# A change to a kernel

A Trainium2 kernel in raw Bass. Each change is traced through the code before it is run; then its result is given, and at the end why.

## The inputs

The reference program's inputs, by name, type and shape:

~~~text
L0_attn_x: float32 [16, 512, 256]
L0_attn_qkv_w: float32 [256, 768]
L0_attn_qkv_b: float32 [768]
L0_attn_rq_w: float32 [256, 64]
L0_attn_rq_b: float32 [64]
L0_attn_rkv_w: float32 [256, 128]
L0_attn_rkv_b: float32 [128]
L0_attn_rout_w: float32 [64, 256]
L0_attn_rout_b: float32 [256]
L0_attn_out_w: float32 [256, 256]
L0_attn_out_b: float32 [256]
L0_attn_gl_w: float32 [16, 1]
L0_attn_gr_w: float32 [16, 1]
L0_ffn_gate_w: float32 [8, 256]
L0_ffn_w_gate: float32 [8, 256, 352]
L0_ffn_w_up: float32 [8, 256, 352]
L0_ffn_w_down: float32 [8, 352, 256]
L0_ffn_sw_gate: float32 [256, 704]
L0_ffn_sw_up: float32 [256, 704]
L0_ffn_sw_down: float32 [704, 256]
~~~

## The kernel

This version passes the check below. Parts that the changes do not touch are left out, as marked.

~~~python
import concourse.bass as bass
from concourse import mybir
from contextlib import ExitStack
from math import prod
class Steps:
    def __init__(self, sem, per, before=0):
        self.sem, self.per, self.before, self.at, self.done = sem, per, before, 0, None
    def begin(self, seq):
        self.seq, self.at = seq, 0
    def next(self):
        self.at += 1
        return self.sem, self.before + self.seq * self.per + self.at
    def end(self):
        assert self.at == self.per, (self.at, self.per)
class Banks:
    def __init__(self, uses, full, free, late=(), seqs=None):
# ... lines 17 to 23 left out
    def free(self, name):
        return self.frees[self.bank(name)]
# ... lines 26 to 40 left out
    def read(self, seq, name):
        b, k = self.where[name]
        return self.frees[b], self.count(seq, b, k + 1)
# ... lines 44 to 46 left out
    def filled(self, seq, name):
        b, k = self.where[name]
        return self.fulls[b], self.count(seq, b, k + 1)
class Rounds:
# ... lines 51 to 57 left out
    def free(self, name):
        return self.frees[self.bank(name)]
# ... lines 60 to 67 left out
    def read(self, seq, name):
        return self.free(name), self.count(seq, name, 1)
    def filled(self, seq, name):
        return self.full(name), self.count(seq, name, 1)
def sandwich_kernel(nc, x, qkv_w, qkv_b, rq_w, rq_b, rkv_w, rkv_b, rout_w, rout_b, out_w, out_b, gl_w, gr_w,
# ... lines 73 to 75 left out
    P = 128
    SEQS, S, D = x.shape
    T = S // P
    C = D // P
    HEADS, HD = 16, D // 16
    G, HG = 4, 4
    PAD = P // HG
# ... lines 83 to 86 left out
    E, F = w_gate.shape[0], w_gate.shape[2]
    FS = sw_gate.shape[1]
# ... lines 89 to 99 left out
    ROUTE_STEPS, END_STEPS, WEIGHT_STEPS, LAST_STEPS = 20, 25, 15, 17
    xn2_dram = nc.dram_tensor("xn2_scratch", (SEQS, S, D), f32, kind="Internal").ap()
    with ExitStack() as ctx:
        def sem(name):
            return ctx.enter_context(nc.semaphore(name))
# ... lines 105 to 107 left out
        psum = banks + [ctx.enter_context(nc.psum_tensor(f"bank{b}", [P, 512], f32)) for b in range(4, 8)]
        ident = ctx.enter_context(nc.sbuf_tensor("ident", [P, P], f32))
        HALF = SEQS // 2
# ... lines 111 to 114 left out
        FCS = -(-FS // P)
# ... lines 116 to 119 left out
        CHUNKS = E * C
# ... lines 121 to 123 left out
        def sb(name, shape, dt=f32):
            return phase.enter_context(nc.sbuf_tensor(name, shape, dt))
# ... lines 126 to 146 left out
        wsd_h = sb("wsd_h", [P, FCS, D], f32r)
        wsd_l = sb("wsd_l", [P, FCS, D], f32r)
# ... lines 149 to 154 left out
        h_l = sb("h_l", [P, 2, S], f32r)
        rt = sb("rt", [P, 8, T, E])
# ... lines 157 to 163 stand in the diff
        base_p = sb("base_p", [P, E + 1])
        falling = sb("falling", [P, E])
        wgu_h = sb("wgu_h", [P, E * C, 2, F], f32r)
        wgu_l = sb("wgu_l", [P, E * C, 2, F], f32r)
# ... lines 168 to 173 left out
        SHORT = words(arena, rT_h, rT_l, h_f, h_h, h_l, rt, rt1, pos, pos_f, wr, before, all_ones, base, base_p, falling)
# ... lines 175 to 182 left out
        reserve("gate_and_up", words(wgu_h, wgu_l))
# ... lines 184 to 195 left out
        assert words(s_y, sT_h, sT_l, s_f, s_h, s_l) <= words(wgu_h, wgu_l)
# ... lines 197 to 205 left out
        wsd_f = raw[:, C * 2 * FS:C * 2 * FS + FCS * D].rearrange("p (n d) -> p n d", d=D)
        wd_f = raw.rearrange("p (n x d) -> p n x d", n=FCE, x=E)
        rows_b = arena[:, 0:2 * T * D].rearrange("p (u t d) -> p u t d", u=2, d=D)
        probs, picked = (rows_a[:, 1, 2 * k:2 * k + 2, :].rearrange("p t d -> p (t d)").rearrange("p (n x) -> p n x", x=E) for k in range(2))
        logits_read = lg_all[:, :, :].rearrange("p n x -> p (n x)")
# ... lines 211 to 216 stand in the diff
        with attention:
            def sb(name, shape, dt=f32):
                return attention.enter_context(nc.sbuf_tensor(name, shape, dt))
            kS = sb("kS", [P, 2, HEADS // 2, S], f32r)
            qS = sb("qS", [P, 2, HEADS // 2, S], f32r)
            v_sb = sb("v_sb", [P, 2, T, HEADS, PAD])
# ... lines 223 to 324 left out
            def at(i, n):
                return i == n
# ... lines 327 to 361 left out
            ffn_zeroed, ffn_consts, down_in = sem("ffn_zeroed"), sem("ffn_consts"), sem("down_in")
            router_in, shared_high, shared_split = sem("router_in"), sem("shared_high"), sem("shared_split")
            piece_in = [sem("pieces_gate_up_in"), sem("pieces_down_in")]
            stage_in, chunk_high, stage_split = sem("stage_in"), sem("chunk_high"), sem("stage_split")
            counted, table_ready, spare_ready = sem("counted"), sem("table_ready"), sem("spare_ready")
            spare_cleared, spare_zeroed = sem("spare_cleared"), sem("spare_zeroed")
# ... lines 368 to 373 stand in the diff
            step_route, step_end, step_weight = sem("step_route"), sem("step_end"), sem("step_weight")
            index_ready, exp_ready, weights_known = sem("index_ready"), sem("exp_ready"), sem("weights_known")
            small = Rounds([["xT0b", "lgb", "xT0a", "lga"], ["rkb", "xT1b", "rka", "xT1a"]],
                           {"xT0b": 0, "lgb": 0, "xT0a": 0, "lga": 0, "rkb": 1, "rka": 1, "xT1b": 0, "xT1a": 0},
                           HALF, [sem("small_full0"), sem("small_full1")], [sem("small_free0"), sem("small_free1")])
            SM = [psum[6], psum[7]]
            again = Rounds([["x0"], ["x1"]], {"x0": 0, "x1": 0}, HALF, [sem("again_full0"), sem("again_full1")],
                           [sem("again_free0"), sem("again_free1")])
            gates2 = Banks([[f"g{n}" for n in range(0, FCS, 2)], [f"g{n}" for n in range(1, FCS, 2)]],
                           [sem("gate_full0"), sem("gate_full1")], [sem("gate_free0"), sem("gate_free1")])
            ys = Banks([["y0"], ["y1"]], [h_used, h_used], [sem("ys_free0"), sem("ys_free1")])
            YB = [psum[4], psum[5]]
            def small_bank(name, m):
                opening = {"xT0b": 0, "lgb": 0, "xT1b": 1, "xT0a": 2, "xT1a": 3}
                return psum[opening[name]] if m == 0 and name in opening else SM[small.bank(name)]
            def reached(eng, s, value):
                if value > 0:
                    eng.wait_ge(s, value)
            def sequence_of(kind, m):
                return m if kind == "a" else HALF + m
            def item_of(kind, m):
                return 2 * m + (0 if kind == "b" else 1)
            def exact(e, out_, lh, ll, rh, rl, first, last):
                e.matmul(out_, lh, rh, start=first, stop=False, skip_group_check=True)
                e.matmul(out_, lh, rl, start=False, stop=False, skip_group_check=True)
                return e.matmul(out_, ll, rh, start=False, stop=last, skip_group_check=True)
            def part_of(n):
                return slice(0, P) if n < FCS - 1 else slice(P - fs[n], P)
            def gate_up(pe, i, n, rT_h, rT_l):
                reached(pe, *gates2.drained(i, f"g{n}"))
                reached(pe, h_ready, FCS * i + n - 1)
# ... lines 405 to 410 left out
            def shared_down(pe, i, n, h_h, h_l):
                r = part_of(n)
                pe.wait_ge(hl_ready, FCS * i + n + 1)
                if n == 0:
                    for name in ("y0", "y1"):
                        reached(pe, *ys.drained(i, name))
# ... lines 417 to 426 left out
            def gate_silu(act, i, n, h_f):
                act.wait_ge(*gates2.filled(i, f"g{n}"))
                reached(act, hl_ready, FCS * i + n - 1)
                nc.scalar.activation(h_f[part_of(n), n % 2, :], psum[n % 2][0:fs[n], :], ACT.Silu).then_inc(gates2.free(f"g{n}"), 1)
            def hidden_high(act, i, n, h_f, h_h):
                r = part_of(n)
                act.wait_ge(h_ready, FCS * i + n + 1)
                reached(act, h_used, FCS * i + n - 1)
                nc.scalar.activation(h_h[r, n % 2, :], h_f[r, n % 2, :], ACT.Copy).then_inc(hh_ready, 1)
            def shared_result(act, i, n, y_of):
                act.wait_ge(h_used, FCS * (i + 1))
                nc.scalar.activation(y_of(n), YB[n][:, :], ACT.Copy).then_inc(ys.free(f"y{n}"), 1)
            def hidden(dve, i, n, h_f):
                r = part_of(n)
                dve.wait_ge(*gates2.read(i, f"g{n}"))
# ... lines 442 to 444 left out
            def hidden_low(dve, i, n, h_f, h_h, h_l):
                r = part_of(n)
                dve.wait_ge(hh_ready, FCS * i + n + 1)
# ... lines 448 to 457 left out
            for n in range(FCS):
                for r in ((part_of(n),) if n < FCS - 1 else (slice(0, P // 2), slice(P // 2, P))):
# ... lines 460 to 462 left out
            def turn_rows(pe, kind, m):
# ... lines 464 to 466 left out
                for c in range(C):
                    name = f"xT{c}{kind}"
                    reached(pe, *small.drained(m, name))
                    for t in range(T):
                        op = nc.tensor.matmul(small_bank(name, m)[:, t * P:(t + 1) * P], items[kind][:, m % 2, t, c * P:(c + 1) * P], ident[:, :],
                                      start=True, stop=True, is_transpose=True)
                    op.then_inc(small.full(name), 1)
            def logits(pe, kind, m):
                if m >= HALF:
                    return
                name = f"lg{kind}"
                for c in range(C):
                    if kind == "a":
                        pe.wait_ge(copied_a, C * m + c + 1)
# ... lines 481 to 491 stand in the diff
                if kind == "a":
                    act.wait_ge(*small.filled(m, "lgb"))
                elif m > 0:
                    act.wait_ge(*small.filled(m - 1, "lga"))
                for c in range(C):
                    name = f"xT{c}{kind}"
                    act.wait_ge(*small.filled(m, name))
                    op = nc.scalar.activation(rF[:, c, :], small_bank(name, m)[:, :], ACT.Copy)
                    op.then_inc(small.free(name) if kind == "b" else copied_a, 1)
            def rows_high(act, m):
                if m >= HALF:
                    return
                for c in range(C):
                    nc.scalar.activation(rT_h[:, c, :], small_bank(f"xT{c}a", m)[:, :], ACT.Copy).then_inc(xh2_ready, 1)
            route, ending = Steps(step_route, ROUTE_STEPS), Steps(step_end, END_STEPS)
# ... lines 507 to 515 left out
            L, eq, key, oh1, rest, oh2, both, cpre = (rt[:, k, :, :] for k in range(8))
            def largest(dve, scores_, m, k, oh):
                step_on(dve, route, nc.vector.tensor_reduce(m, scores_, AX.X, ALU.max))
                step_on(dve, route, nc.vector.tensor_tensor(eq, scores_, over_e(m), ALU.is_equal))
                step_on(dve, route, nc.vector.tensor_tensor(key, eq, over_t(falling[:, :]), ALU.mult))
                step_on(dve, route, nc.vector.tensor_reduce(k, key, AX.X, ALU.max))
                step_on(dve, route, nc.vector.tensor_tensor(oh, key, over_e(k), ALU.is_equal))
# ... lines 523 to 536 stand in the diff
                if m >= HALF:
                    return
                for c in range(C):
                    name = f"xT{c}a"
                    dve.wait_ge(xh2_ready, C * m + c + 1)
                    nc.vector.tensor_tensor(rT_l[:, c, :], small_bank(name, m)[:, :], rT_h[:, c, :].bitcast(f32),
                                    ALU.subtract).then_inc(small.free(name), 1)
            def choose_second(dve, kind, m):
# ... lines 545 to 548 left out
                nc.vector.tensor_tensor(lg_all[:, tiles, :], L, over_e(m1), ALU.subtract)
                nc.vector.tensor_copy(oh_all[:, 0, tiles, :], oh1)
                nc.vector.tensor_copy(oh_all[:, 1, tiles, :], oh2)
                step_on(dve, route, nc.vector.tensor_tensor(both, oh1, oh2, ALU.add))
                step_on(dve, route, nc.vector.tensor_copy(cpre[:, 0, :], member[:, :]))
                for t in range(1, T):
                    step_on(dve, route, nc.vector.tensor_tensor(cpre[:, t, :], cpre[:, t - 1, :], both[:, t - 1, :], ALU.add))
                nc.vector.tensor_tensor(member[:, :], cpre[:, T - 1, :], both[:, T - 1, :], ALU.add).then_inc(member_ready, 1)
            def place(dve, kind, m):
# ... lines 558 to 560 left out
                dve.wait_ge(*small.filled(m, name))
                nc.vector.tensor_tensor(eq, SM[small.bank(name)][:, 0:T * E].rearrange("p (t x) -> p t x", t=T),
                                over_t(base[:, :]), ALU.add).then_inc(small.free(name), 1)
                dve.wait_ge(*small.read(m, name))
                for k, oh in ((0, oh1), (1, oh2)):
                    step_on(dve, route, nc.vector.tensor_tensor(key, oh, eq, ALU.mult))
                    step_on(dve, route, nc.vector.tensor_reduce(pos_f[:, :, k], key, AX.X, ALU.add))
                reached(dve, scattered[kind][m % 2], 16 * 2 * T * (m // 2))
                nc.vector.tensor_copy(pos_all[:, tiles, :], pos_f[:, :, :])
                nc.vector.tensor_copy(pos[:, slot, :, :], pos_f[:, :, :]).then_inc(pos_ready, 1)
                route.end()
            def routing_constants(dve):
                ending.begin(0)
# ... lines 574 to 580 left out
            def first_chunk(act, m, n):
                gate_silu(act, m, n, h_f)
                if n == 3:
                    rows_copy(act, "b", m + 1)
                if n == FCS - 1:
# ... lines 586 to 592 stand in the diff
                    act.wait_ge(piece_in[n > 0], 16 * (2 * C if n == 0 else FCS + 1))
                if n == 2 * C:
                    act.wait_ge(prob_used, UNITS * SEQS)
                nc.scalar.activation(hi, full, ACT.Copy).then_inc(shared_high, 1)
# ... lines 597 to 606 left out
            def load_rows(sp, kind, m):
                if m >= HALF:
                    return
                reached(sp, scattered[kind][m % 2], 16 * 2 * T * (m // 2))
                sp.dma_start(items[kind][:, m % 2, :, :], xn2_dram[sequence_of(kind, m)].rearrange("(t p) d -> p t d", p=P)
                             ).then_inc(rows_in[kind][m % 2], 16)
            def again_turn(pe, q):
                pe.wait_ge(rows_in["a"][q % 2], 16 * (HALF // 2 + q // 2 + 1))
                for c in range(C):
                    reached(pe, *again.drained(q, f"x{c}"))
                    for t in range(T):
                        op = nc.tensor.matmul(SM[c][:, t * P:(t + 1) * P], rows_a[:, q % 2, t, c * P:(c + 1) * P], ident[:, :],
                                              start=True, stop=True, is_transpose=True)
                    op.then_inc(again.full(f"x{c}"), 1)
            def again_high(act, q):
                for c in range(C):
                    act.wait_ge(*again.filled(q, f"x{c}"))
                    nc.scalar.activation(sT_h[:, c, :], SM[c][:, :], ACT.Copy).then_inc(xh2_ready, 1)
            def again_low(dve, q):
                for c in range(C):
                    dve.wait_ge(xh2_ready, C * (HALF + q) + c + 1)
                    nc.vector.tensor_tensor(sT_l[:, c, :], SM[c][:, :], sT_h[:, c, :].bitcast(f32),
                                            ALU.subtract).then_inc(again.free(f"x{c}"), 1)
            block = program.enter_context(nc.Block())
            @block.sync
            def _(sp):
# ... lines 633 to 637 left out
                def load_x(i):
                    if i > 0:
                        sp.wait_ge(*front.filled(i - 1, "xT1"))
                    sp.dma_start(x_in[:, :, :], x[i].rearrange("(t p) d -> p t d", p=P)).then_inc(x_loaded, 16)
                def spread_heads(i, buf, half):
# ... lines 643 to 646 left out
                    for j, name, dst, high, low in ((1, "k", kS, (0, 2), 1), (0, "q", qS, (0, 1), 2)):
# ... lines 648 to 653 left out
                        sp.wait_ge(*front.read(i, f"{name}{half}"))
# ... lines 655 to 681 left out
                    body(i, i % 2)
                for par in range(2):
# ... lines 684 to 692 stand in the diff
                load_rows(sp, "a", 0)
                for full, src in shared_loads[2 * C:]:
# ... lines 695 to 701 left out
            def _(pool_):
                e = nc.gpsimd
                for tile in (x_res, bqk, brq, brk, latT, rv_mask, wrout, v_sb, rkD, ident):
# ... lines 705 to 707 left out
                pool_.wait_ge(zeroed, 1)
# ... lines 709 to 712 left out
                for n, part in enumerate(parts):
                    e.memset(part, 1.0).then_inc(zeroed, 1)
                    pool_.wait_ge(zeroed, n + 2)
# ... lines 716 to 719 left out
                pool_.wait_ge(consts, 1)
                e.affine_select(out=ident[:, :], in_=ident[:, :], compare_op=ALU.not_equal, fill=1.0, base=0,
# ... lines 722 to 732 left out
                pool_.wait_ge(consts, 2)
# ... lines 734 to 737 left out
                def inverse_root(k, i):
                    pool_.wait_ge(var_ready[k], i + 1)
                    e.tensor_tensor(rstd[:, k, :], var[:, k, :], power[:, :], ALU.pow).then_inc(rstd_ready[k], 1)
                def select(i, u):
                    b = u % T
                    for hp in range(2):
                        pool_.wait_ge(*keyed.read(i, f"T{u}{hp}"))
# ... lines 745 to 752 left out
                def weigh_latents(i, n):
                    if n == 0:
                        pool_.wait_ge(lat_inverse, i + 1)
# ... lines 756 to 758 left out
                def latent_keys(i):
                    pool_.wait_ge(*front.read(i, "rkv"))
                    if i > 0:
                        pool_.wait_ge(*front.filled(i - 1, "ls1"))
                    e.tensor_tensor(rkD[0:LAT, :, :], rk_mask[0:LAT, :, :], rk_t[0:LAT, :].unsqueeze(1).to_broadcast([LAT, LH, LAT]),
                                    ALU.mult).then_inc(keys_ready, 1)
                def latent_values(i):
                    if i > 0:
                        pool_.wait_ge(*front.filled(i - 1, "lo"))
                    e.tensor_tensor(rvD[:, :, :], rv_mask[:, :, :], rv_t[:, :].unsqueeze(1).to_broadcast([P, 2, LAT]),
                                    ALU.mult).then_inc(values_ready, 1)
                def weigh_remote(i, p):
                    if p == 0:
                        pool_.wait_ge(gate_known, i + 1)
# ... lines 773 to 776 left out
                def mix(i, p):
                    pool_.wait_ge(gated, 2 * i + p + 1)
                    pool_.wait_ge(remote_weighed, 2 * i + p + 1)
# ... lines 780 to 782 left out
                def constants():
                    pool_.wait_ge(prob_used, UNITS * SEQS)
# ... lines 785 to 791 stand in the diff
                    e.iota(iota_i[:, 1, 0:E], pattern=[[-1, E]], base=E, channel_multiplier=0)
                    e.iota(grid_i[:, 0:NBLK], pattern=[[1, NBLK]], base=0, channel_multiplier=0)
                    e.iota(grid_i[:, NBLK:], pattern=[[1, E]], base=0, channel_multiplier=0).then_inc(ffn_consts, 1)
                def body(i, buf):
                    prev, nxt = i - 1, i + 1
                    before, after = i - 2, i + 2
# ... lines 798 to 803 stand in the diff
                            constants()
                        if u == 4 and live(after):
# ... lines 806 to 821 left out
            def _(act):
                e = nc.scalar
                def minus_max(i, buf, g):
                    act.wait_ge(*front.filled(i, f"m{g}"))
                    act.wait_ge(max_placed[g], 16 * i)
                    e.activation(maxT[:, g, :], FB[front.bank(f"m{g}")][0:HG * T, 0:P], ACT.Copy,
                                 scale=-1.0).then_inc(front.free(f"m{g}"), 1)
                    act.wait_ge(*front.read(i, f"m{g}"))
# ... lines 830 to 839 left out
                def turned_x(i):
                    if i > 0:
                        act.wait_ge(*front.filled(i - 1, "q1"))
                    for c in range(C):
                        act.wait_ge(*front.filled(i, f"xT{c}"))
                        e.activation(xT_h[:, c, :], FB[front.bank(f"xT{c}")][:, :], ACT.Identity).then_inc(xTh_ready, 1)
                def pooled(i):
                    act.wait_ge(pool_done, i + 1)
                    if i > 0:
                        act.wait_ge(*front.filled(i - 1, "rkv"))
                    e.activation(pool2[:, :, :, :], pool[:, :, :].unsqueeze(2).to_broadcast([P, C, 2, LAT]), ACT.Copy,
                                 scale=1.0 / LC).then_inc(pool_ready, 1)
                def exps(i, u):
                    w = WIN if u % T < T - 1 else P
                    act.wait_ge(prob_used, max(UNITS * i + u - SLOTS + 1, 0))
                    for hp in range(2):
                        act.wait_ge(*keyed.filled(i, f"T{u}{hp}"))
# ... lines 857 to 859 left out
                def keep_pv(i, g):
                    act.wait_ge(prob_used, UNITS * i + T * (g + 1))
                    if i > 0:
                        act.wait_ge(*front.filled(i - 1, "a3"))
                    e.activation(pvT[:, g, :], PV[:, :], ACT.Copy).then_inc(pv_read, 1)
                def head_high(i, j, half):
                    name = "qk"[j] + str(half)
                    act.wait_ge(*front.filled(i, name))
# ... lines 868 to 870 left out
                def values(i, buf, t):
                    name = f"v{t}"
                    act.wait_ge(*front.filled(i, name))
                    e.activation(v_sb[:, buf, t, :, 0:VC], FB[front.bank(name)][:, 0:DA].rearrange("p (h w) -> p h w", w=VC),
                                 ACT.Copy).then_inc(front.free(name), 1)
                def keep_local(i, t):
                    act.wait_ge(*front.filled(i, f"a{t}"))
                    act.wait_ge(mixed_ready, 2 * i)
                    e.activation(loc[:, t, :, :], FB[front.bank(f"a{t}")][:, :].rearrange("p (n w) -> p n w", w=PAD)[:, :, 0:HD + 2],
                                 ACT.Copy).then_inc(front.free(f"a{t}"), 1)
                def keep_remote(i, t):
                    act.wait_ge(*front.filled(i, f"r{t}"))
                    act.wait_ge(mixed_ready, 2 * i)
                    if i > 0:
                        act.wait_ge(*front.filled(i - 1, "mix1"))
                    e.activation(rem[:, t, :], FB[front.bank(f"r{t}")][:, 0:DA], ACT.Copy).then_inc(front.free(f"r{t}"), 1)
# ... lines 887 to 889 left out
                def mix_high(i, p):
                    name = f"mix{p}"
                    act.wait_ge(*front.filled(i, name))
                    if i > 0:
                        act.wait_ge(*front.filled(i - 1, f"out{p}"))
                    e.activation(mixT_h[:, 2 * p:2 * p + 2, :, :].rearrange("p u c n -> p (u c n)"), FB[front.bank(name)][:, :],
                                 ACT.Copy).then_inc(mixTh_ready, 1)
                def keep_att(i, p):
                    name = f"out{p}"
                    act.wait_ge(*front.filled(i, name))
                    act.wait_ge(x1_ready, i)
                    e.activation(att[:, 2 * p:2 * p + 2, :].rearrange("p t d -> p (t d)"), FB[front.bank(name)][:, :],
                                 ACT.Copy).then_inc(front.free(name), 1)
                def latent_keys_values(i):
                    act.wait_ge(*front.filled(i, "rkv"))
# ... lines 905 to 908 left out
                    e.activation(rv_t[:, :], both[:, LAT:2 * LAT], ACT.Copy).then_inc(front.free("rkv"), 1)
                def latent_queries(i):
                    act.wait_ge(*front.filled(i, "rq"))
                    if i > 0:
                        act.wait_ge(*front.filled(i - 1, "ls1"))
                    e.activation(rqT[0:LAT, :], FB[front.bank("rq")][0:LAT, :], ACT.Identity,
                                 bias=brq[0:LAT, 0:1]).then_inc(front.free("rq"), 1)
                def latent_exp(i):
                    for n in range(2):
                        act.wait_ge(*front.read(i, f"ls{n}"))
                    e.activation(lat[:, :, :, :], lat[:, :, :, :], ACT.Exp, scale=SCALE).then_inc(lat_exp, 1)
                def turned_latents(i):
                    for hp in range(2):
                        act.wait_ge(*front.filled(i, f"lT{hp}"))
                    for hp in range(2):
                        e.activation(latpT[:, hp, :], FB[front.bank(f"lT{hp}")][:, :],
                                     ACT.Copy).then_inc(front.free(f"lT{hp}"), 1)
                def latent_out(i):
                    act.wait_ge(*front.filled(i, "lo"))
                    if i > 0:
                        act.wait_ge(*front.filled(i - 1, "r3"))
                    e.activation(latT[0:LAT, :], FB[front.bank("lo")][0:LAT, :],
                                 ACT.Copy).then_inc(front.free("lo"), 1)
                def body(i, buf):
                    prev, nxt = i - 1, i + 1
                    before, after = i - 2, i + 2
                    for u in range(UNITS):
# ... lines 936 to 977 left out
                                latent_queries(nxt)
                        if u == 7 and live(nxt):
# ... lines 980 to 985 stand in the diff
                            if live(nxt):
                                head_high(nxt, 0, 1)
                            if live(prev):
                                gate_exp(prev)
                        if at(i, SEQS) and u == 9:
# ... lines 991 to 1019 left out
                        if at(i, SEQS) and u == 15:
# ... lines 1021 to 1025 left out
                    body(i, i % 2)
                keep_att(SEQS - 1, 1)
                hidden_high(act, 0, 0, h_f, h_h)
                for n in (1, 2, 3):
                    first_chunk(act, 0, n)
                normed(2, SEQS - 1, x_res, (0, 1))
                first_chunk(act, 0, 4)
                normed(2, SEQS - 1, x_res, (2, 3))
            @block.vector
            def _(dve):
# ... lines 1036 to 1046 left out
                setup.begin(0)
# ... lines 1048 to 1111 left out
                def latents_a(i, n):
                    lat_a[n].begin(i)
                    name = f"ls{n}"
                    if n == 0 and (i > 0):
                        dve.wait_ge(*front.filled(i - 1, "lo"))
                    dve.wait_ge(*front.filled(i, name))
# ... lines 1118 to 1121 left out
                    e.tensor_tensor(lat[:, 2 * n:2 * n + 2, :, :].rearrange("p t h l -> p (t h) l"),
                                    FB[front.bank(name)][:, :].rearrange("p (a l) -> p a l", l=LAT),
                                    m.unsqueeze(2).to_broadcast([P, 2 * LH, LAT]), ALU.subtract).then_inc(front.free(name), 1)
# ... lines 1125 to 1136 left out
                def xT_low(i, c):
# ... lines 1138 to 1144 left out
                    e.tensor_tensor(xT_l[:, c, :], src[:, :], xT_h[:, c, :].bitcast(f32), ALU.subtract
                                    ).then_inc(front.free(f"xT{c}"), 1)
# ... lines 1147 to 1304 left out
            def _(pe):
# ... lines 1306 to 1348 left out
                def weigh_values(i, buf, u):
# ... lines 1350 to 1354 left out
                    for h in range(HG):
                        op = e.matmul(PV[h * PAD:(h + 1) * PAD, b * P:b * P + w], v_sb[:, buf, b, g * HG + h, :],
                                      prob[:, u % SLOTS, 2 * (h % 2) + h // 2, 0:w], start=(b == 0), stop=(b == T - 1),
                                      skip_group_check=True)
# ... lines 1359 to 1420 left out
                def latent_scores(i, n):
                    name = f"ls{n}"
                    pe.wait_ge(*front.read(i, "rq"))
# ... lines 1424 to 1439 left out
                def remote(i, t):
                    name = f"r{t}"
                    if t == 0:
                        pe.wait_ge(*front.read(i, "lo"))
# ... lines 1444 to 1456 left out
                def project_out(i, p):
                    name = f"out{p}"
                    pe.wait_ge(*front.read(i, f"mix{p}"))
# ... lines 1460 to 1472 left out
                def body(i, buf):
                    prev, nxt, after = i - 1, i + 1, i + 2
                    for u in range(UNITS):
# ... lines 1476 to 1519 left out
                        if at(i, SEQS) and u == 7:
                            pe.wait_ge(score_free, UNITS * SEQS)
                            turn_rows(pe, "b", 0)
# ... lines 1523 to 1528 stand in the diff
                            project(nxt, 0, 1)
# ... lines 1530 to 1546 left out
                        if at(i, SEQS) and u == 13:
                            pe.wait_ge(shared_split, 2 * C)
                            for c in range(C):
                                pe.wait_ge(*small.read(0, f"xT{c}a"))
# ... lines 1551 to 1562 left out
                for p in range(2):
                    pe.wait_ge(*front.read(SEQS - 1, f"out{p}"))
        ffn = ExitStack()
        with ffn:
            def sb(name, shape, dt=f32):
                return ffn.enter_context(nc.sbuf_tensor(name, shape, dt))
# ... lines 1569 to 1576 left out
            with shared:
# ... lines 1578 to 1581 left out
                def _(sp):
# ... lines 1583 to 1602 left out
                    for m in range(HALF):
# ... lines 1604 to 1612 left out
                        for name in ("y0", "y1"):
                            sp.wait_ge(*ys.read(m, name))
                        sp.dma_start(ys_dram[m].rearrange("(t p) d -> p t d", p=P), y_sb[:, :, :]).then_inc(ys_stored, 16)
                @block.gpsimd
                def _(gp):
                    e = nc.gpsimd
                    def scatter(kind, m):
                        gp.wait_ge(pos_ready, item_of(kind, m) + 1)
                        slot = 2 * (m % 2) + (0 if kind == "b" else 1)
                        for t in range(T):
                            for k in range(2):
                                e.indirect_dma_start(out=xg_dram, out_offset=bass.IndirectOffsetOnAxis(ap=pos[:, slot, t, k:k + 1], axis=0),
# ... lines 1625 to 1630 stand in the diff
                        e.tensor_tensor(lo, chunk_in[:, :], hi.bitcast(f32), ALU.subtract).then_inc(stage_split, 1)
                    for m in range(HALF):
# ... lines 1633 to 1639 left out
                        if m == HALF - 1:
                            gp.wait_ge(*small.filled(HALF - 1, "lga"))
# ... lines 1642 to 1645 left out
                def _(act):
                    def result(m):
# ... lines 1648 to 1653 stand in the diff
                            result(m - 1)
                        for n in range(1, FCS):
# ... lines 1656 to 1661 left out
                def _(dve):
# ... lines 1663 to 1667 left out
                    def expert_blocks():
                        dve.wait_ge(counted, 1)
                        link(ending, e.tensor_copy(counts[:, :], SM[0][:, 0:E]))
# ... lines 1671 to 1692 left out
                        dve.wait_ge(*small.filled(HALF - 1, "lga"))
# ... lines 1694 to 1708 left out
                    for m in range(HALF):
                        if m == 1:
                            dve.wait_ge(stored, 32 * SEQS)
                        if m > 0:
                            hidden(dve, m, 0, h_f)
# ... lines 1714 to 1720 stand in the diff
                            if m == HALF - 1:
                                choose_second(dve, "a", m)
                            hidden_low(dve, m, 2, h_f, h_h, h_l)
                            hidden(dve, m, 3, h_f)
                            if m < HALF - 1:
                                choose_second(dve, "a", m)
# ... lines 1727 to 1739 stand in the diff
                    e = nc.tensor
                    def ranks(kind, m):
                        name = f"rk{kind}"
                        pe.wait_ge(member_ready, item_of(kind, m) + 1)
                        reached(pe, *small.drained(m, name))
                        out_ = SM[small.bank(name)][:, 0:T * E]
                        e.matmul(out_, before[:, :], rt[:, 6, :, :].rearrange("p t x -> p (t x)"), start=True, stop=False)
                        e.matmul(out_, all_ones[:, :], rt[:, 7, :, :].rearrange("p t x -> p (t x)"), start=False, stop=True
                                 ).then_inc(small.full(name), 1)
                    def count():
                        pe.wait_ge(*small.read(HALF - 1, "lga"))
# ... lines 1751 to 1756 stand in the diff
                            ranks("b", 0)
# ... lines 1758 to 1765 stand in the diff
                            ranks("a", m)
                        gate_up(pe, m, 4, rT_h, rT_l)
                        if m < HALF - 1:
                            ranks("a", m)
                        logits(pe, "b", m + 1)
# ... lines 1771 to 1776 stand in the diff
                        shared_down(pe, m, 4, h_h, h_l)
                        logits(pe, "a", m + 1)
                        if m + 1 < HALF:
# ... lines 1780 to 1785 stand in the diff
                def sb(name, shape, dt=f32):
                    return experts.enter_context(nc.sbuf_tensor(name, shape, dt))
# ... lines 1788 to 1824 left out
                def _(act):
# ... lines 1826 to 1828 left out
                    def rows_high(b, u):
                        act.wait_ge(bx_full, b + 1)
                        e.activation(bxT_h[:, u, :, :].rearrange("p c n -> p (c n)"), psum[6 + u][:, 0:D], ACT.Copy).then_inc(bx_high, 1)
                    def gate(b, u):
                        act.wait_ge(bg_full, b + 1)
                        e.activation(b_h[:, u, :], psum[u][:, 0:F], ACT.Silu).then_inc(bg_silu, 1)
                    def hidden_turned(b, u):
                        act.wait_ge(bt_full, b + 1)
                        e.activation(bhT_h[:, u, 0:FULL, :].rearrange("p n k -> p (n k)"), psum[4][:, 0:FULL * P], ACT.Copy)
                        e.activation(bhT_h[0:REST, u, FULL, :], psum[4][0:REST, FULL * P:(FULL + 1) * P], ACT.Copy).then_inc(bt_high, 1)
                    def result(b, u, j):
# ... lines 1840 to 1842 left out
                        e.activation(b_y[:, u, :], psum[5][:, 0:D], ACT.Copy).then_inc(by_read, 1)
# ... lines 1844 to 1846 left out
                    for n in range(FCE):
                        e.activation(wd_h[0:fe[n], n, :, :], wd_f[0:fe[n], n, :, :], ACT.Copy).then_inc(down_high, 1)
# ... lines 1849 to 1867 left out
                def _(dve):
# ... lines 1869 to 1874 left out
                    def gated_hidden(b, u):
                        dve.wait_ge(bg_silu, b + 1)
                        e.tensor_tensor(b_h[:, u, :], b_h[:, u, :], psum[2 + u][:, 0:F], ALU.mult).then_inc(bh_ready, 1)
# ... lines 1878 to 2037 left out
            with last:
                def sb(name, shape, dt=f32):
                    return last.enter_context(nc.sbuf_tensor(name, shape, dt))
# ... lines 2041 to 2286 left out
~~~

## The check

Each version is built for the chip and then run in the instruction-level simulator with its race detector on. The run must end, and the outputs must be finite and agree with the reference within bounds. A version can fail by a data race, a semaphore race, a deadlock, NaN or inf, wrong values, a read of memory that it has not written, or a refusal by the build. The simulator fills memory that was never written with NaN and refuses most reads of bytes that still belong to an earlier tile. The race detector takes semaphore waits and drains, with what follows from them, as order. Queue order serves between TensorE's matmuls and transposes, except in the row-tile case below; on another engine it does not order a compute instruction's write after an earlier compute instruction's read, whatever the distance. It also counts as data races, when nothing orders them, two engines on one PSUM bank and 32-partition quadrant, reads included; two matmuls from different row tiles of one tiling mode into one bank and quadrant; and two Pool instructions in which different Q7 cores both read or both write the same 16 partitions, the cores being counted from each operand's start partition. A wait on an engine's compute instruction covers its earlier compute instructions. Most reads of SBUF or PSUM bytes last written under another tensor's name are refused, padding included.

## Change 1, to the kernel above

~~~diff
--- before.py
+++ after.py
@@ -157,7 +157,7 @@
         rt1 = sb("rt1", [P, 4, T])
         pos = sb("pos", [P, 4, T, 2], i32)
         pos_f = sb("pos_f", [P, T, 2])
-        wr = sb("wr", [P, C, E])
+        wr = sb("wr", [P, (C - 1) * E + PAD])
         before = sb("before", [P, P])
         all_ones = sb("all_ones", [P, P])
         base = sb("base", [P, E])
@@ -211,6 +211,7 @@
         z_sum = logits_read[:, 0:4 * TILES].rearrange("p (k n) -> p k n", k=4)
         moved = logits_read[:, 4 * TILES:5 * TILES]
         rF = arena[:, 2 * T * D:2 * T * D + C * S].rearrange("p (c s) -> p c s", c=C)
+        lg_kept = wgu_l[:, E * C - 1, 1, 0:P].bitcast(f32)
         items = {"a": rows_a, "b": rows_b}
         program = ExitStack()
         attention = ExitStack()
@@ -368,6 +369,7 @@
             rows_in = {kind: [sem(f"rows_{kind}{u}_in") for u in range(2)] for kind in "ab"}
             scattered = {kind: [sem(f"rows_{kind}{u}_scattered") for u in range(2)] for kind in "ab"}
             xh2_ready, copied_a = sem("xh2_ready"), sem("copied_a")
+            lg_turned, lg_read = sem("lg_turned"), sem("lg_read")
             pos_ready, member_ready = sem("pos_ready"), sem("member_ready")
             h_ready, hh_ready, hl_ready = sem("h_ready"), sem("hh_ready"), sem("hl_ready")
             h_used, ys_stored = sem("h_used"), sem("ys_stored")
@@ -481,11 +483,27 @@
                     else:
                         pe.wait_ge(*small.read(m, f"xT{c}b"))
                 reached(pe, *small.drained(m, name))
-                for t in range(T):
-                    for c in range(C):
-                        op = nc.tensor.matmul(small_bank(name, m)[:, t * E:(t + 1) * E], rF[:, c, t * P:(t + 1) * P], wr[:, c, :],
-                                      start=(c == 0), stop=(c == C - 1))
+                for c in range(C):
+                    for t in range(T):
+                        op = nc.tensor.matmul(small_bank(name, m)[t * PAD:(t + 1) * PAD, 0:P], wr[:, c * E:c * E + PAD],
+                                      rF[:, c, t * P:(t + 1) * P], start=(c == 0), stop=(c == C - 1), skip_group_check=True)
                 op.then_inc(small.full(name), 1)
+            def turned_bank(kind, m):
+                return SM[0][:, P:2 * P] if m == 0 else psum[3][:, 0:P] if kind == "b" else psum[3][:, P:2 * P]
+            def turn_logits(pe, kind, m):
+                if m >= HALF:
+                    return
+                pe.wait_ge(*small.read(m, f"lg{kind}"))
+                reached(pe, lg_read, item_of(kind, m) - 1)
+                nc.tensor.matmul(turned_bank(kind, m), lg_kept, ident[:, :],
+                                 start=True, stop=True, is_transpose=True).then_inc(lg_turned, 1)
+            def keep_logits(act, kind, m):
+                if m >= HALF:
+                    return
+                name = f"lg{kind}"
+                act.wait_ge(*small.filled(m, name))
+                reached(act, lg_turned, item_of(kind, m))
+                nc.scalar.activation(lg_kept, small_bank(name, m)[:, 0:P], ACT.Copy).then_inc(small.free(name), 1)
             def rows_copy(act, kind, m):
                 if m >= HALF:
                     return
@@ -523,14 +541,13 @@
             def take_logits(dve, kind, m):
                 if m >= HALF:
                     return
-                name = f"lg{kind}"
-                route.begin(item_of(kind, m))
-                dve.wait_ge(*small.filled(m, name))
-                nc.vector.tensor_copy(L, small_bank(name, m)[:, 0:T * E].rearrange("p (t x) -> p t x", t=T)).then_inc(small.free(name), 1)
+                dve.wait_ge(lg_turned, item_of(kind, m) + 1)
+                nc.vector.tensor_copy(L, turned_bank(kind, m).rearrange("p (t x) -> p t x", t=T)[:, :, 0:E]).then_inc(lg_read, 1)
             def choose_first(dve, kind, m):
                 if m >= HALF:
                     return
-                dve.wait_ge(*small.read(m, f"lg{kind}"))
+                route.begin(item_of(kind, m))
+                dve.wait_ge(lg_read, item_of(kind, m) + 1)
                 largest(dve, L, m1, k1, oh1)
                 step_on(dve, route, nc.vector.scalar_tensor_tensor(rest, oh1, NEG, L, ALU.mult, ALU.add))
             def rows_low(dve, m):
@@ -586,7 +603,10 @@
                     rows_high(act, m + 1)
                 hidden_high(act, m, n, h_f, h_h)
                 if n == 4:
+                    keep_logits(act, "b", m + 1)
                     rows_copy(act, "a", m + 1)
+                if n == FCS - 1:
+                    keep_logits(act, "a", m + 1)
             def shared_high_part(act, n):
                 full, hi, _ = shared_pieces[n]
                 if n in (0, 2 * C):
@@ -684,9 +704,10 @@
                     sp.wait_ge(*keyed.all_filled(SEQS - 1, f"T0{par}"))
                 for full, src in shared_loads[:2 * C]:
                     sp.dma_start(full, src).then_inc(piece_in[0], 16)
+                sp.wait_ge(ffn_zeroed, 1)
                 with nc.allow_non_contiguous_dma(reason="the router's 2048 weights, once"):
                     for c in range(C):
-                        sp.dma_start(wr[:, c, :], gate_w[:, c * P:(c + 1) * P].rearrange("e p -> p e")).then_inc(router_in, 16)
+                        sp.dma_start(wr[:, c * E:(c + 1) * E], gate_w[:, c * P:(c + 1) * P].rearrange("e p -> p e")).then_inc(router_in, 16)
                 body(SEQS - 1, 1)
                 sp.wait_ge(prob_used, UNITS * SEQS)
                 load_rows(sp, "b", 0)
@@ -785,7 +806,7 @@
                     e.memset(member[:, :], 0.0)
                     e.memset(all_ones[:, :], 1.0)
                     e.memset(before[:, :], 1.0).then_inc(ffn_zeroed, 1)
-                    pool_.wait_ge(ffn_zeroed, 1)
+                    pool_.wait_ge(ffn_zeroed, 2)
                     e.affine_select(out=before[:, :], in_=before[:, :], compare_op=ALU.is_gt, fill=0.0, base=0,
                                     pattern=[[1, P]], channel_multiplier=-1)
                     e.iota(iota_i[:, 0, :], pattern=[[REGION, E + 1]], base=0, channel_multiplier=1)
@@ -798,6 +819,8 @@
                     for u in range(UNITS):
                         if live(i):
                             select(i, u)
+                        if at(i, SEQS - 1) and u == 0:
+                            e.memset(wr[:, :], 0.0).then_inc(ffn_zeroed, 1)
                         if u == 2 and live(before):
                             inverse_root(1, before)
                         if at(i, SEQS) and u == 3:
@@ -980,6 +1003,7 @@
                             head_high(nxt, 1, 1)
                         if at(i, SEQS) and u == 7:
                             rows_copy(act, "b", 0)
+                            keep_logits(act, "b", 0)
                         if at(i, SEQS - 1) and 8 <= u < 8 + 2 * C:
                             shared_high_part(act, u - 8)
                         if u == 8:
@@ -1523,6 +1547,7 @@
                             pe.wait_ge(router_in, 16 * C)
                             logits(pe, "b", 0)
                             turn_rows(pe, "a", 0)
+                            turn_logits(pe, "b", 0)
                         if u == 7 and live(nxt):
                             project(nxt, 1, 1)
                         if u == 8 and live(nxt):
@@ -1625,6 +1650,8 @@
                                                      in_=items[kind][:, m % 2, t, :], in_offset=None).then_inc(scattered[kind][m % 2], 16)
                     def split_chunk(k):
                         hi, lo = (w[:, k, :, :].rearrange("p k f -> p (k f)") for w in (wgu_h, wgu_l))
+                        if k == CHUNKS - 1:
+                            gp.wait_ge(lg_turned, 2 * HALF)
                         gp.wait_ge(stage_in, 32 * (k + 1))
                         e.tensor_copy(hi, chunk_in[:, :]).then_inc(chunk_high, 1)
                         gp.wait_ge(chunk_high, k + 1)
@@ -1648,6 +1675,7 @@
                         reached(act, ys_stored, 16 * m)
                         for n in range(2):
                             shared_result(act, m, n, lambda n: y_sb[:, 2 * n:2 * n + 2, :].rearrange("p t d -> p (t d)"))
+                    keep_logits(act, "a", 0)
                     for m in range(HALF):
                         if m > 0:
                             hidden_high(act, m, 0, h_f, h_h)
@@ -1714,7 +1742,6 @@
                             hidden_low(dve, m, 0, h_f, h_h, h_l)
                             hidden(dve, m, 1, h_f)
                             place(dve, "b", m)
-                            take_logits(dve, "a", m)
                             hidden_low(dve, m, 1, h_f, h_h, h_l)
                             hidden(dve, m, 2, h_f)
                             choose_first(dve, "a", m)
@@ -1727,13 +1754,14 @@
                             hidden_low(dve, m, 3, h_f, h_h, h_l)
                         place(dve, "a", m)
                         hidden(dve, m, 4, h_f)
-                        take_logits(dve, "b", m + 1)
                         hidden_low(dve, m, 4, h_f, h_h, h_l)
-                        choose_first(dve, "b", m + 1)
                         hidden(dve, m, 5, h_f)
                         rows_low(dve, m + 1)
                         hidden_low(dve, m, 5, h_f, h_h, h_l)
+                        take_logits(dve, "b", m + 1)
+                        choose_first(dve, "b", m + 1)
                         choose_second(dve, "b", m + 1)
+                        take_logits(dve, "a", m + 1)
                     expert_blocks()
                 @block.tensor
                 def _(pe):
@@ -1751,6 +1779,7 @@
                         e.matmul(SM[0][:, 0:E], all_ones[:, :], member[:, :], start=True, stop=True).then_inc(counted, 1)
                     for m in range(HALF):
                         if m > 0:
+                            pe.wait_ge(lg_read, 2 * m + 2)
                             gate_up(pe, m, 1, rT_h, rT_l)
                             ranks("b", m)
                         else:
@@ -1758,8 +1787,12 @@
                             logits(pe, "a", 0)
                             pe.wait_ge(shared_split, SHARED)
                         gate_up(pe, m, 2, rT_h, rT_l)
+                        if m == 0:
+                            turn_logits(pe, "a", 0)
                         shared_down(pe, m, 0, h_h, h_l)
                         gate_up(pe, m, 3, rT_h, rT_l)
+                        if m == 0:
+                            pe.wait_ge(lg_read, 2)
                         turn_rows(pe, "b", m + 1)
                         shared_down(pe, m, 1, h_h, h_l)
                         if m == HALF - 1:
@@ -1771,6 +1804,7 @@
                         shared_down(pe, m, 2, h_h, h_l)
                         turn_rows(pe, "a", m + 1)
                         gate_up(pe, m, 5, rT_h, rT_l)
+                        turn_logits(pe, "b", m + 1)
                         if m == HALF - 1:
                             count()
                         shared_down(pe, m, 3, h_h, h_l)
@@ -1780,6 +1814,7 @@
                             for c in range(C):
                                 pe.wait_ge(*small.read(m + 1, f"xT{c}a"))
                             gate_up(pe, m + 1, 0, rT_h, rT_l)
+                        turn_logits(pe, "a", m + 1)
                         shared_down(pe, m, 5, h_h, h_l)
             experts = ExitStack()
             with experts:
~~~

### Trace

1. Hunks in order.
- `wr` becomes `[P, (C - 1) * E + PAD]`.
- `lg_kept` is a 128-word view of the last `wgu_l` chunk.
- Semaphores `lg_turned` and `lg_read` are new.
- `logits` now writes 32-partition blocks. `turned_bank`, `turn_logits` and `keep_logits` are new.
- `take_logits` reads `turned_bank` and increments `lg_read`. `route.begin` moves to `choose_first`.
- `first_chunk` gains two `keep_logits`.
- SP waits for `ffn_zeroed` before loading `wr`. Pool waits for 2 instead of 1 and clears `wr` in body SEQS-1.
- ACT and PE gain b/0 calls at u == 7. `split_chunk` waits for `lg_turned`.
- ACT gains `keep_logits(act, "a", 0)` at the head of the shared block.
- DVE moves its takes. PE gains turns and `lg_read` waits.

2. Shapes. "the router's 2048 weights" with C * P * E = 2048 and rows of 512 per sequence (banks `[P, 512]`, T blocks of P) give C = 2, E = 8, T = 4. `wr` has 8 + 32 = 40 columns. The operand for c = 0 is columns 0:32, for c = 1 columns 8:40. The memset covers 16:40, so nothing unwritten is read. Output rows are 32t to 32t+31; rows 32t+8 onward are finite surplus, and the take uses only `[:, :, 0:E]`.

3. Does `start` in the new c-outer loop clear another t's sum? Start partitions are 0, 32, 64 and 96. The Trainium skill's PSUM page makes the zero region the bank times the quadrants written, so each c = 0 matmul clears only its own quadrant. The sums for c = 1 then add. Legal column tiles, one row tile.

4. Layout after the turn: `lg_kept` holds partition 32t+e, column row-in-tile. Its transpose has partition row, column 32t+e. `"p (t x) -> p t x", t=T` with 0:E matches L. Both operands are fp32 in SBUF and the output is fp32.

5. `wr` ordering. The Pool memset makes `ffn_zeroed` 1, SP waits for 1 and then issues the DMA, PE waits for `router_in` 16 * C. The memset of `before` makes 2 and the `affine_select` waits for 2. Whether the memset itself follows older users of those bytes rests on `select`, which waits for `keyed.read(i, "T00")` and `"T01"`; SP used to wait for `keyed.all_filled(SEQS - 1, ...)` of those names. The body of `select` and the placement are left out in part. Other waits on `ffn_zeroed`, if any, are not printed.

6. `lg_kept` reuse. Items: b/m is 2m, a/m is 2m+1. keep of item k waits for `lg_turned` ≥ k, so the previous turn has read it. turn of item k waits for `small.read(m, lg..)`, which the keep's increment of `small.free` supplies. The view is written whole before each read, under `wgu_l`. The last weight chunk waits for `lg_turned` 2 * HALF, so Pool does not overwrite it early. Does that wait hang? The turns do not need that chunk in any printed line.

7. L on DVE. `take_logits(dve, "a", m + 1)` follows `choose_second(dve, "b", m + 1)`, which read L in the subtract into `lg_all`. The later `step_on` operations (`both`, `cpre`) appear to be waited upon and cover that read. `route.begin` now stands after the take of the next item, so the steps of b end before those of a begin. Closed as far as the printed `step_on` calls show.

8. First bank, m = 0. Both turns use `SM[0][:, P:2 * P]`, which is psum[6]. `lga` of m = 0 is written to psum[6] as well. It needs `small.drained(0, "lga")`, which stands behind `xT0a` being released by DVE `rows_low`. If the b/0 take precedes that on DVE, it is covered. The DVE lines are left out, and so is the assignment of PV and FB over banks 4 to 7, on which the u == 7 write depends.

9. Second bank, m ≥ 1: b uses `psum[3][:, 0:P]`, a uses `psum[3][:, P:2 * P]`. Does `gate_up(pe, m, 5)` hold psum[3] too? The operand line is left out. `part_of` places the last chunk at `slice(P - fs[n], P)` while its gate is at `[0:fs[n]]`, which fits a last chunk sharing one bank. Reuse by chunk 1 of the next m is held by `pe.wait_ge(lg_read, 2 * m + 2)`, the count after the a take of m. That side is consistent.

10. Now the two turns against the two takes within psum[3], loop trip m = 0, targets b/1 (item 2) and a/1 (item 3).
- PE, after `gate_up(pe, 0, 5)`: turn b/1 waits for `lg_read` ≥ 1, writes psum[3] columns 0:128, `lg_turned` becomes 3.
- DVE: take b/1 waits for `lg_turned` ≥ 3, reads psum[3] columns 0:128, `lg_read` becomes 3.
- PE: turn a/1 waits for `lg_read` ≥ `item_of - 1` = 2 and writes psum[3] columns 128:256.

The value 2 is reached by the take of a/0, so it says nothing of the b/1 take, which raises it to 3. The columns differ, but bank and all four quadrants are the same. The PSUM page names such a write against a VectorE read as a collision whatever the columns.

11. Could another wait on the way order them?
- Turn a/1 waits for `small.read(1, "lga")`, ACT's keep. ACT reached it through `hidden_high(act, 0, 5)`, which needs `h_ready` 6, from `hidden(dve, 0, 5)`. On DVE that stands before `rows_low(dve, 1)`, `hidden_low(dve, 0, 5)` and then the b/1 take.
- keep a/1 also waits for `lg_turned` ≥ 3, the PE turn only.
- `small.read(1, "xT{c}a")` comes from `rows_low(dve, 1)`, again before the take.
- `shared_down(pe, 0, 4)` needs `hl_ready` 5, from `hidden_low(dve, 0, 4)`, earlier still. `gate_up(pe, 1, 0)` needs `h_ready` 5 and the drain of the previous even-numbered gate bank.
- `shared_down(pe, 0, 5)`, needing `hl_ready` 6, is issued after turn a/1, and would not cover the take either.
- The next wait that covers it is `lg_read` 2m+2 = 4 in trip m = 1, too late.

No chain reaches the b/1 take before turn a/1.

12. Middle trip m: turn a/(m+1) waits for 2m+2 while take b/(m+1) yields 2m+3; same gap. Last trip: both return at `m >= HALF`. Existence needs HALF ≥ 2, which the `m == 1` branch and the two-slot buffers imply.

13. Hangs: take a/(m+1) on DVE needs turn a, which needs ACT's keep after chunk 5, whose DVE inputs precede it. The wait of `lg_read` ≥ 2 before `turn_rows(pe, "b", 1)` is met by the a/0 take, whose line stands in left-out DVE code or before the loop. No cycle appears in print.

14. Weighing: values and layout look right. The gap in step 10 holds on every schedule, since the detector judges by order. The unseen bank map and other `ffn_zeroed` users add lesser risk, also mostly of data-race kind. Expected: a data race report on psum[3], the PE turn of a/1 against the DVE `tensor_copy` of b/1.

Verdict before the run: it fails with a data race (chance of passing: 8 in 100).

### Result

The version deadlocked.

~~~text
DeadlockException: Deadlock detected!
simulate(): machine quiescent with 33 timeline(s) still parked — deadlock:
  core 0 I-18323: parked on SemWait { wait: SyncWait { sync_type: semaphore, id: 208, ant_name: Some("small_free0"), wait_mode: sem_ge_imm, wait_value: Some(4), wait_reg: None }, receive_overhead_ns: 29 }
  core 0 I-2155: parked on SemWait { wait: SyncWait { sync_type: semaphore, id: 138, ant_name: Some("var_ready2"), wait_mode: sem_ge_imm, wait_value: Some(16), wait_reg: None }, receive_overhead_ns: 35 }
  core 0 I-5631: parked on SemWait { wait: SyncWait { sync_type: semaphore, id: 195, ant_name: Some("h_ready"), wait_mode
~~~

## Trying a fix

The printed head of the message has a wait for small_free0 at 4, another for var_ready2 at 16, and one on h_ready whose count is cut off. Bank 0 frees xT0b, lgb, xT0a and lga, so 4 is `small.read(0, "lga")`: PE in `turn_logits(pe, "a", 0)`. The added `keep_logits(act, "a", 0)` supplies it, but heads ACT's shared block, behind `first_chunk(act, 0, 2)`, whose `hidden_high` needs `h_used` 1 from `shared_down(pe, 0, 0)`, behind that turn. DVE's take of a/0 likely stands before the `hidden` that ACT's h_ready wait needs, and var_ready2 follows on DVE. The keep must precede ACT's chunks 1 and 2, hence directly after chunk 0. Step 10's race is separate: item k's turn must wait for k takes.

~~~diff
--- before.py
+++ after.py
@@ -495,5 +495,5 @@
                     return
                 pe.wait_ge(*small.read(m, f"lg{kind}"))
-                reached(pe, lg_read, item_of(kind, m) - 1)
+                reached(pe, lg_read, item_of(kind, m))
                 nc.tensor.matmul(turned_bank(kind, m), lg_kept, ident[:, :],
                                  start=True, stop=True, is_transpose=True).then_inc(lg_turned, 1)
@@ -1051,4 +1051,5 @@
                 keep_att(SEQS - 1, 1)
                 hidden_high(act, 0, 0, h_f, h_h)
+                keep_logits(act, "a", 0)
                 for n in (1, 2, 3):
                     first_chunk(act, 0, n)
@@ -1676,5 +1677,4 @@
                         for n in range(2):
                             shared_result(act, m, n, lambda n: y_sb[:, 2 * n:2 * n + 2, :].rearrange("p t d -> p (t d)"))
-                    keep_logits(act, "a", 0)
                     for m in range(HALF):
                         if m > 0:
~~~

The keep of a/0 now needs only PE's logits, issued before the turn, and `lg_turned` 1, so PE, ACT and DVE can advance. It also precedes the keep of b/1, as `lg_kept` requires. Turn a/1 waits for `lg_read` 3, given after `hidden_low(dve, 0, 5)`, which needs nothing behind that turn. Remaining risks are left-out DVE lines, earlier users of the `lg_kept`, `wr` and psum[6] bytes, and races that the deadlock hid. Passing is somewhat more likely than not. Chance of passing: 60 in 100.

The patched version passed the check.

The run confirms that moving the keep ends the deadlock; the patched version was not run on a chip. No run tested the `lg_read` edit alone, so step 10's race is not proven. The patch cures the fault and keeps the change, giving up overlap of turn a/1 with take b/1. "Must precede ACT's chunks 1 and 2" is shown in print for chunk 2 only. For chunk 1, `reached(act, h_used, FCS * i + n - 1)` asks for 0, and whether its `h_ready` wait also needs the keep depends on the place of the a/0 take on DVE, which is not printed and was a guess.

## Why change 1 failed

Each engine's waits block its later instructions, so a cycle of such waits hangs. The rule comes from the code, and a chip would hang too, since its semaphore waits are the same; not run.

Before the change DVE took `lga` straight from its PSUM bank. PE first needed that read at `turn_rows(pe, "b", m + 1)`, after `gate_up(pe, m, 3, rT_h, rT_l)`, so no PE call ahead of that `turn_rows` waited for that read itself.

The trace in hindsight. Step 13 went wrong by an omission: "ACT's keep after chunk 5, whose DVE inputs precede it" describes the a/(m+1) handoff, and the a/0 handoff was not followed. Its claim that the wait of `lg_read` ≥ 2 "is met by the a/0 take" was false: that take waits for `lg_turned` 2, which the blocked turn never gives. Step 1 had listed `keep_logits(act, "a", 0)` "at the head of the shared block", but no step laid that against the order of PE's calls. Step 13's "No cycle appears in print" was therefore false. A second cycle was in print as well: `first_chunk(act, 0, 4)` issues the keep of b/1, which waits for `lg_turned` 2, ahead of the keep of a/0 that the turn giving this count needs. Moving the keep removes both.

Steps 10 to 12 found a different fault, a PSUM bank conflict between the a/1 turn and the b/1 take, which the deadlock comes before. No run reported it. The reasoning agrees with the code and the PSUM page, and the patched version, whose wait is 3 for a/1, lacks it. Step 14 ranked that fault first only because the hang was missed.

To carry over. When a change adds a handoff between in-order engines, write out both queues for the first item separately, especially where its code stands in another block than the loop's. Check that nothing ahead of the producer waits, directly or through other engines, for work that the consumer's engine issues after its own wait.
